# A change to a kernel

A Trainium2 kernel in raw Bass. Each change is traced through the code before it is run; then its result is given, and at the end why.

## The kernel

This version passes the check below. Parts that the changes do not touch are left out, as marked.

~~~python
from contextlib import ExitStack
import concourse.bass as bass
from concourse import mybir
ALU = mybir.AluOpType
ACT = mybir.ActivationFunctionType
F32 = mybir.dt.float32
BF16 = mybir.dt.bfloat16
F32R = mybir.dt.float32r
P = 128
C = 64
HC = 4
GR = 4
DI = 32
NS = 16
H = W = 56
HW = H * W
HALF = W // 2
PIX = H * HALF
KW = 9
# ... lines 20 to 37 stand in the diff
def columns(pack):
    at, out = 0, {}
    for name, n in pack:
        out[name] = (at, at + n)
        at += n
    return out, at
def build(nc, x, pack_a, pack_c, pack_d, pack_s, out):
    N = x.shape[0]
    PAIRS = N // 2
# ... lines 47 to 49 left out
    T = 448
    TR = T // W
    KT = HW // T
    ST = 2 * KT
    UN = 4 * GR
    GRP = N // 2
    CH = GRP // 2
    assert CH % 2 == 0
    ca, na = columns(PACK_A)
    cc, ncc = columns(PACK_C)
    cd, nd = columns(PACK_D)
# ... lines 61 to 66 stand in the diff
            return ctx.enter_context(nc.semaphore(name))
        def sb(stack, name, shape, dt=F32):
            return stack.enter_context(nc.sbuf_tensor(name, shape, dt))
        ps = ctx.enter_context(nc.psum_tensor("ps", [P, 8, 512], F32))
        bn = sb(ctx, "bn", [P, 24])
# ... lines 72 to 75 left out
            xparts = sb(m, "xparts", [P, 2, 2, HALF + 1, W + 2], F32R)
            yin = sb(m, "yin", [P, 2, PIX])
            yout = sb(m, "yout", [P, 2, PIX])
            stats = sb(m, "stats", [P, N * QT, 6])
        with ExitStack() as m:
# ... lines 81 to 88 stand in the diff
            xres = sb(m, "xres", [P, T])
            xcen = sb(m, "xcen", [P, T])
            xsq = sb(m, "xsq", [P, T])
            xvar = sb(m, "xvar", [P, T])
            xrstd = sb(m, "xrstd", [P, T])
# ... lines 94 to 99 left out
            dexp = sb(m, "dexp", [P, T])
            dln = sb(m, "dln", [P, T])
            dw = sb(m, "dw", [P, T])
            dq = sb(m, "dq", [P, T])
# ... lines 104 to 114 stand in the diff
            otile = sb(m, "otile", [P, 2, TR, HALF + 1])
        with ExitStack() as m:
            wd = sb(m, "wd", [P, nd])
            ws = sb(m, "ws", [P, ns])
            rmix = sb(m, "rmix", [P, 9, C + 1])
# ... lines 120 to 123 left out
            R = sb(m, "R", [P, GRP, PIX])
            pv = sb(m, "pv", [P, 2, 4, CH, HALF + 2 * PADS])
        phase_done = sem("phase_done")
        pack_in = sem("pack_in")
# ... lines 128 to 130 left out
        def conv_sems(s):
            return {n: sem(f"{s}_{n}") for n in (
                "weights_ready", "in_loaded0", "in_loaded1", "padded", "high", "split",
# ... lines 134 to 137 left out
        pads_zeroed = sem("pads_zeroed")
        S = {n: sem("c_" + n) for n in (
            "gates", "zeroed", "prep", "wdt_mm", "ready", "ln_loaded", "x_summed", "x_relu", "centred",
            "squared", "var_copied", "rstd", "scaled", "xn_ready",
# ... lines 142 to 149 stand in the diff
        def vec_a(i):
            return wa[:, ca["vecs"][0] + i:ca["vecs"][0] + i + 1]
        def vec_c(i):
            return wc[:, cc["vecs"][0] + i:cc["vecs"][0] + i + 1]
# ... lines 154 to 159 left out
        def conv_pe(pe, s, layer):
            pe.wait_ge(s["weights_ready"], 1)
            with pe.Fori(0, PAIRS) as i:
                for b in range(2):
                    pe.wait_ge(s["split"], i * 2 + (b + 1))
                    for q in range(QT):
                        pe.wait_ge(s["psum_free"], i * 8 + b * QT + q + 1)
                        for kx in range(3):
                            for ab in range(2):
                                for part in range(2):
                                    mm = pe.matmul(ps[:, b * QT + q, 0:QN], signs[:, layer, kx * 2 + ab, :],
                                                   xparts[:, b, part, q * QR + ab:q * QR + ab + QR, kx:kx + W],
                                                   start=(kx + ab + part == 0), stop=(kx + ab + part == 4))
# ... lines 173 to 178 left out
        def split_low(v, s, n, b):
            v.wait_ge(s["high"], n + 1)
            v.tensor_tensor(xparts[:, b, 1, :, :], xpad[:, b, :, :], xparts[:, b, 0, :, :].bitcast(F32), ALU.subtract)\
                .then_inc(s["split"], 1)
        def conv_dve(v, s, ready, i, b, last=False):
            n = i * 2 + b
            for q in range(QT):
# ... lines 186 to 192 left out
                v.tensor_copy(yout[:, b, q * QN:(q + 1) * QN], ps[:, b * QT + q, 0:QN]).then_inc(s["out_ready"], 1)
                v.bn_stats(stats[:, i * 8 + (b * QT + q), :], ps[:, b * QT + q, 0:QN]).then_inc(s["psum_free"], 1)
# ... lines 195 to 202 left out
        def batch_stats(v, s, g0, scale, shift):
# ... lines 204 to 213 left out
            step(v.tensor_copy(col(4, 2), ps[:, 0, 0:2]))
# ... lines 215 to 221 left out
            step(v.tensor_tensor(col(scale), vec_a(g0), col(8), ALU.mult))
            step(v.scalar_tensor_tensor(col(shift), col(scale), col(6), vec_a(g0 + 1), ALU.mult, ALU.add))
        def rstd_act(a, s):
# ... lines 225 to 227 left out
            a.activation(col(8), col(14), ACT.Exp, scale=-0.5).then_inc(s["stat_rstd"], 1)
        def halves_pe(pe, s):
            pe.wait_ge(s["stat_mean"], 1)
            pe.matmul(ps[:, 0, 0:2], wa[:, ca["halves"][0]:ca["halves"][1]], col(2, 2),
# ... lines 232 to 234 left out
        assert len(UB) == ST
        BC = ["bc0", "bc1"]
        AHEAD = [(n, k) for k in range(6) for n in ("lnc", "lnv")] + [(n, 0) for n in ["u", "z", "dt"] + BC] + \
            [(n, 1) for n in ("u", "z", "dt")]
        BASE = len(AHEAD)
        AT = {}
        for t in range(ST):
            for name in TASKS:
                if not name.startswith("ln") or t == 0 or t >= 8:
# ... lines 244 to 257 stand in the diff
                self.tile = p * ST + t
                self.next = p * ST + (t + 1)
                self.next_u = UB[(t + 1) % ST]
                self.par = (t + 1) % 2
                ft = (t + 2) % ST
                self.far = p * ST + (t + 2)
                self.far_s, self.far_k, self.far_u = ft // KT, ft % KT, UB[ft]
                self.far_xn = (p + (t + 2) // ST) * KT + ft % KT + 1
                self.has_ln = t == 0 or t >= 8
                self.ln = p * KT + 6 if t == 0 else p * KT + (KT + t - 8)
                self.ln_k = 6 if t == 0 else t - 8
                self.ln_pair = p if t == 0 else (p + 1) % PAIRS
                self.ln_out = p * ST if t == 0 else p * ST + t
            def tmp(self, name):
                i = AT[(self.t, name)]
                return self.p * TMP + (i + BASE), (i + BASE) % 2
            def two_back(self, name):
                order = [n for n in TASKS if not n.startswith("ln") or self.has_ln]
                i = order.index(name) - 2
                if i < 0:
                    return order[i], self.next - 1 if order[i].startswith("bc") else self.far - 1
                back = order[i]
                return back, self.next if back.startswith("bc") else self.ln if back.startswith("ln") else self.far
        class Ahead:
            def __init__(self, k):
                self.k, self.ahead = k, True
                self.par, self.next, self.next_u = 0, 0, 0
                self.far, self.far_s, self.far_k, self.far_u, self.far_xn = k, 0, k, UB[k], k + 1
                self.ln, self.ln_k, self.ln_pair, self.ln_out = k, k, 0, 0
            def tmp(self, name):
                i = AHEAD.index((name, self.k))
                return i, i % 2
            def two_back(self, name):
                i = AHEAD.index((name, self.k)) - 2
                return AHEAD[i] if i >= 0 else None
        def wait_bank(pe, st, name):
            back = st.two_back(name)
            if back is None:
                return
            back, n = back
            if back.startswith("bc"):
                pe.wait_ge(S["bc_ready"], n * 2 + int(back[2:]) + 1)
            elif back.startswith("ln"):
                pe.wait_ge(S["squared" if back == "lnc" else "var_copied"], n + 1)
            elif back == "z":
                pe.wait_ge(S["sz_ready"], n + 2)
            else:
                pe.wait_ge(S[{"u": "u_ready", "dt": "d_relu"}[back]], n + 1)
        def tmp_pe(pe, st, name, emit):
            n, bank = st.tmp(name)
            wait_bank(pe, st, name)
            emit(ps[:, TMP_BANK + bank, 0:T]).then_inc(S["tmp_done"], 1)
# ... lines 310 to 340 left out
        def act_task(a, st, name):
            n, bank = st.tmp(name)
            src = ps[:, TMP_BANK + bank, 0:T]
            a.wait_ge(S["tmp_done"], n + 1)
            if name == "u":
                if not st.ahead:
                    a.wait_ge(S["y_gated"], st.tile + 2)
                a.activation(u[:, st.far_u, :], src, ACT.Silu, bias=vec_c(2)).then_inc(S["u_ready"], 1)
            elif name == "z":
                a.activation(sz[:, st.far_u, :], src, ACT.Silu).then_inc(S["sz_ready"], 1)
            elif name == "dt":
                if not st.ahead or st.k:
                    a.wait_ge(S["delta"], st.far)
                a.activation(dabs[:, :], src, ACT.Abs, bias=vec_c(3)).then_inc(S["d_abs"], 1)
                a.activation(drelu[:, :], src, ACT.Relu, bias=vec_c(3)).then_inc(S["d_relu"], 1)
                a.wait_ge(S["d_abs"], st.far + 1)
                a.activation(dexp[:, :], dabs[:, :], ACT.Exp, scale=-1.0).then_inc(S["d_exp"], 1)
# ... lines 358 to 362 left out
            elif name.startswith("bc"):
                if not st.ahead:
                    a.wait_ge(S["prod_done"], st.tile * UN + UN)
                a.copy(bsp[:, st.par, int(name[2:]), :], src).then_inc(S["bc_ready"], 1)
            elif name == "lnc":
                if not (st.ahead and st.k == 0):
                    a.wait_ge(S["scaled"], st.ln)
                a.copy(xcen[:, :], src).then_inc(S["centred"], 1)
                a.activation(xsq[:, :], src, ACT.Square).then_inc(S["squared"], 1)
            else:
                a.activation(xvar[:, :], src, ACT.Ln, bias=vec_c(5)).then_inc(S["var_copied"], 1)
                a.wait_ge(S["var_copied"], st.ln + 1)
                a.activation(xrstd[:, :], xvar[:, :], ACT.Exp, scale=-0.5).then_inc(S["rstd"], 1)
        def ln_load(sp, st):
            if not (st.ahead and st.k == 0):
                sp.wait_ge(S["x_summed"], st.ln)
            a = st.ln_k * T
            for dst, src in ((lnx, x), (lny, y2)):
                v = src.rearrange("(g n) c h w -> g (n c) (h w)", n=2)
                sp.dma_start(dst[:, :], v[st.ln_pair, :, a:a + T]).then_inc(S["ln_loaded"], 16)
        def ln_sum(v, st):
            v.wait_ge(S["ln_loaded"], (st.ln + 1) * 32)
            if not (st.ahead and st.k == 0):
# ... lines 386 to 388 left out
        def ln_relu(a, st):
            a.wait_ge(S["x_summed"], st.ln + 1)
            if not (st.ahead and st.k == 0):
                a.wait_ge(S["centred"], st.ln)
            a.activation(xres[:, :], xsum[:, :], ACT.Relu, bias=col(SHIFT2)).then_inc(S["x_relu"], 1)
        def ln_scale(v, st):
            v.wait_ge(S["rstd"], st.ln + 1)
            if not (st.ahead and st.k == 0):
# ... lines 397 to 399 left out
        def ln_shift(a, st):
            a.wait_ge(S["scaled"], st.ln + 1)
            if not st.ahead:
                a.wait_ge(S["out_mm"], st.ln_out + 2)
            k = st.ln_k * T + 3
            a.activation(xn[:, k:k + T], xg[:, :], ACT.Identity, bias=vec_c(1)).then_inc(S["xn_ready"], 1)
        def delta_log(g, st):
            if not st.ahead:
                g.wait_ge(S["delta"], st.next)
            g.wait_ge(S["d_q"], st.next + 1)
            g.tensor_tensor(ds2[:, :], dexp[:, :], dq[:, :], ALU.subtract).then_inc(S["d_s2"], 1)
            g.wait_ge(S["d_s2"], st.next + 1)
            g.tensor_tensor(ds1[:, :], dln[:, :], ds2[:, :], ALU.add).then_inc(S["d_s1"], 1)
        def delta_min(v, st):
            v.wait_ge(S["d_s1"], st.next + 1)
# ... lines 415 to 422 stand in the diff
            g.wait_ge(S["u_ready"], st.next + 1)
            g.tensor_tensor(dlt[:, 1, :], dlt[:, 0, :], u[:, st.next_u, :], ALU.mult).then_inc(S["delta_u"], 1)
        def cast_part(a, st, part):
            if part == 0:
# ... lines 427 to 484 stand in the diff
            v.wait_ge(S["exp_done"], n + 3)
# ... lines 486 to 492 stand in the diff
            n = st.tile * UN + j
            g.wait_ge(S["scan_done"], n + 9)
            if j == 0:
                g.wait_ge(S["bc_ready"], st.tile * 2 + 2)
            if j % GR == 0:
                g.wait_ge(S["y_summed"], st.tile * 4 + j // GR + 3)
            g.tensor_tensor(prod[:, j % 8, :], hs[:, j, :], bsp[:, st.t % 2, 1, :], ALU.mult)\
                .then_inc(S["prod_done"], 1)
        def sum_states(pe, tile, b, ub=None):
            if b == 0:
                pe.wait_ge(S["y_gated"], tile + 2)
                pe.wait_ge(S["out_evac"], tile * 2 + 3)
                pe.matmul(ps[:, Y_BANK, 0:T], wcs("skip", 0, P), u[:, ub, :], start=True, stop=False)
            for grp in range(GR):
                pe.wait_ge(S["prod_done"], tile * UN + b * GR + grp + 17)
                mm = pe.matmul(ps[DI * grp:DI * (grp + 1), Y_BANK, 0:T], wcs("reduce_n", b, DI),
                               prod[:, (b * GR + grp) % 8, :], start=False, stop=(b == 3))
            mm.then_inc(S["y_summed"], 1)
        def gate(v, tile, ub):
            v.wait_ge(S["y_summed"], tile * 4 + 8)
            v.wait_ge(S["out_mm"], tile + 2)
            v.wait_ge(S["sz_ready"], tile + 2)
            v.tensor_tensor(yg[:, :], ps[:, Y_BANK, 0:T], sz[:, ub, :], ALU.mult).then_inc(S["y_gated"], 1)
        def project_out(pe, tile, s, k):
            pe.wait_ge(S["y_gated"], tile + 3)
            pe.wait_ge(S["out_evac"], tile * 2 + 3)
            for odd, lo in ((1, 0), (0, C)):
                o = ps[lo:lo + C, O_BANK, 0:T // 2]
                pe.matmul(o, wcs("proj_out", 0, C), yg[:, odd:T:2], start=True, stop=False)
                mm = pe.matmul(o, wcs("residual", s, C), xn[:, 3 + k * T + odd:3 + k * T + T:2], start=False, stop=True)
            mm.then_inc(S["out_mm"], 1)
        def evacuate(a, tile, par, n_before):
            a.wait_ge(S["out_mm"], tile + 3)
            a.wait_ge(S[f"out_stored{par}"], n_before * 16 + 16)
            for half, slot in ((0, 1), (1, 0)):
                src = ps[C * half:C * half + C, O_BANK, 0:T // 2].rearrange("p (r j) -> p r j", j=HALF)
                a.copy(otile[C * half:C * half + C, par, :, slot:slot + HALF], src).then_inc(S["out_evac"], 1)
        def store(sp, tile, par, img, k):
            sp.wait_ge(S["out_evac"], tile * 2 + 5)
            sp.dma_start(x3[img, :, k * TR:(k + 1) * TR, :], otile[:, par, :, :]).then_inc(S[f"out_stored{par}"], 16)
        def ended(p, t):
            tile = p * ST + (t - 1)
            tt = (t - 1) % ST
            par = tt % 2
            before = p * KT + (t // 2 if par else (t - 1) // 2)
            img = (p * 2 + (N - 1)) % N if t == 0 else p * 2 + tt // KT
# ... lines 539 to 542 left out
        def scan_loops(e, body, columns_start=lambda: None):
            for d in range(4):
                lo, hi = steps_of(d)
# ... lines 546 to 566 left out
        def _(sp):
            sp.dma_start(wa[:, :], pack_a).then_inc(pack_in, 16)
            sp.wait_ge(pads_zeroed, 1)
            def load_x(i, b):
                im = i * 2 + b
                rows = x[im].rearrange("c (r two) w -> c r two w", two=2)
                sp.dma_start(xpad[0:C, b, 1:HALF + 1, 1:W + 1], rows[:, :, 1, :]).then_inc(sa[f"in_loaded{b}"], 16)
                sp.dma_start(xpad[C:P, b, 0:HALF, 1:W + 1], rows[:, :, 0, :]).then_inc(sa[f"in_loaded{b}"], 16)
            load_x(0, 0)
            load_x(0, 1)
            with sp.Fori(0, PAIRS - 1) as i:
                for b in range(2):
                    sp.wait_ge(sa["split"], i * 2 + (b + 1))
# ... lines 580 to 584 left out
                for b in range(2):
                    sp.wait_ge(sbm["padded"], i * 4 + (b + 1) * 2)
                    sp.dma_start(yin[:, b, :], y1[i * 2 + (2 + b)]).then_inc(sbm[f"in_loaded{b}"], 16)
            barrier(sp, 2)
            sp.dma_start(wc[:, :], pack_c).then_inc(pack_in, 16)
# ... lines 590 to 604 stand in the diff
            sp.wait_ge(S["out_stored0"], (before + 1) * 16)
            barrier(sp, 3)
            sp.dma_start(wd[:, :], pack_d).then_inc(pack_in, 16)
            sp.dma_start(ws[:, :], pack_s).then_inc(pack_in, 16)
            sp.wait_ge(D["zeroed"], 1)
# ... lines 610 to 614 left out
        def _(pe):
# ... lines 616 to 622 left out
            pe.matmul(ps[:, 0, 0:P], wcs("dt_rows", 0, P)[0:HC, :], wcs("dt_rows", 1, P)[0:HC, :],
                      start=True, stop=True).then_inc(S["wdt_mm"], 1)
            pe.wait_ge(S["ready"], 4)
            for k in range(6):
                st = Ahead(k)
                pe_task(pe, st, "lnc")
                pe_task(pe, st, "lnv")
            st = Ahead(0)
# ... lines 631 to 634 left out
            st = Ahead(1)
            for k in range(4):
                conv_tap(pe, st, k)
            pe_task(pe, st, "z")
# ... lines 639 to 656 stand in the diff
                            elif name == "last3":
                                sum_states(pe, tile, 3)
                            elif name.startswith("sum"):
                                sum_states(pe, st.tile, int(name[3:]), UB[t])
                            elif name.startswith("tap"):
                                conv_tap(pe, st, int(name[3:]))
                            elif st.has_ln or not name.startswith("ln"):
                                pe_task(pe, st, name)
            tile, ub, s, k, par, before, img = ended(PAIRS, 0)
# ... lines 666 to 670 left out
            for tap in range(9):
                mm = pe.matmul(ps[:, tap // 5, (tap % 5) * (C + 1):(tap % 5 + 1) * (C + 1)],
# ... lines 673 to 677 left out
            for tap in range(9):
                for half in range(2):
                    pe.matmul(ps[C * half:C * half + C, 2 + tap // 5, (tap % 5) * C:(tap % 5 + 1) * C],
                              rmix[:, tap, 0:C], w3, start=True, stop=True)
            for half in range(2):
                o = slice(C * half, C * half + C)
                pe.matmul(ps[o, 4, 0:9], w3, rmix[:, :, C:C + 1].rearrange("p a b -> p (a b)"), start=True, stop=True)
                pe.matmul(ps[o, 5, 0:1], w3, wd[:, cd["b2"][0]:cd["b2"][1]], start=True, stop=False)
                mm = pe.matmul(ps[o, 5, 0:1], wd[:, cd["b3"][0]:cd["b3"][1]], wd[:, cd["ones"][0]:cd["ones"][1]],
# ... lines 687 to 689 left out
            with pe.Fori(0, 2) as g:
                for ch in range(2):
                    pe.wait_ge(D[f"row{ch}"], g * 220 + 1)
                pe.sem_inc(D["gates"], 1)
# ... lines 694 to 715 left out
                def columns_start():
                    for ch in range(2):
                        pe.wait_ge(D[f"copied{ch}"], g * COPIES + 85)
                    pe.sem_inc(D["gates"], 1)
                scan_loops(pe, body, columns_start)
        @block.scalar
        def _(a):
# ... lines 723 to 737 left out
            def norm(i, b, first):
                a.wait_ge(sbm[f"in_loaded{b}"], (i + 1) * 16)
                if not first:
                    a.wait_ge(sbm["split"], i * 2 + (b - 1))
                for half, slot in ((0, 1), (1, 0)):
                    o = slice(C * half, C * half + C)
                    a.activation(xpad[o, b, slot:slot + HALF, 1:W + 1],
                                 yin[o, b, :].rearrange("p (r w) -> p r w", w=W), ACT.Relu,
                                 bias=bn[o, SHIFT1:SHIFT1 + 1], scale=bn[o, SCALE1:SCALE1 + 1]).then_inc(sbm["padded"], 1)
            def put(i, b):
                a.wait_ge(sbm["out_ready"], i * 8 + (b + 1) * QT)
                rows = y2[i * 2 + b].rearrange("c (r two) w -> c r two w", two=2)
                for half, odd in ((0, 1), (1, 0)):
                    a.dma_start(rows[:, :, odd, :], yout[C * half:C * half + C, b, :].rearrange("p (r w) -> p r w", w=W))\
# ... lines 752 to 766 left out
            a.activation(nega[:, :], wcs("a_log", 0, UN), ACT.Exp).then_inc(S["prep"], 1)
            a.wait_ge(S["prep"], 1)
            a.activation(nega[:, :], nega[:, :], ACT.Copy, scale=-1.0).then_inc(S["ready"], 1)
            a.wait_ge(S["ready"], 4)
            for k in range(6):
                st = Ahead(k)
                ln_relu(a, st)
                act_task(a, st, "lnc")
                act_task(a, st, "lnv")
                ln_shift(a, st)
            for k in range(2):
                st = Ahead(k)
                a.preload_act_table_set("silu_and_others")
                act_task(a, st, "u")
                act_task(a, st, "z")
                a.preload_act_table_set("natural_log_exp_and_others")
                act_task(a, st, "dt")
# ... lines 784 to 791 stand in the diff
                for t in range(ST):
                    st = Step(p, t)
                    tile, ub, s, k, par, before, img = ended(p, t)
                    for j in range(UN):
                        decay(a, *unit(st, j + LEAD["decay"]))
                        for name in ACT_AT.get(j, ()):
                            if name == "silu":
                                a.preload_act_table_set("silu_and_others")
                            elif name == "exp":
                                a.preload_act_table_set("natural_log_exp_and_others")
                            elif name.startswith("cast"):
                                cast_part(a, st, int(name[4]))
                            elif name == "evacuate":
                                evacuate(a, tile, par, before)
                            elif name == "relu":
                                if st.has_ln:
                                    ln_relu(a, st)
                            elif name == "shift":
                                if st.has_ln:
                                    ln_shift(a, st)
                            elif st.has_ln or not name.startswith("ln"):
                                act_task(a, st, name)
            tile, ub, s, k, par, before, img = ended(PAIRS, 0)
            evacuate(a, tile, par, before)
            barrier(a, 3)
            with a.Fori(0, 2) as g:
                for ch in range(2):
                    a.wait_ge(D["evacuated"], (g + 1) * GRP * QT + 8)
                    a.copy(pv[:, ch, 0, :, PADS:PADS + HALF], R[:, ch * CH:(ch + 1) * CH, 0:HALF])\
                        .then_inc(D[f"copied{ch}"], 1)
                def body(d, m, mi, half):
                    r = position(d, m)
                    for ch in range(2):
                        im = slice(ch * CH, (ch + 1) * CH)
                        new = pv[:, ch, mi % 4, :, PADS:PADS + HALF]
                        if d == 0:
                            a.wait_ge(D[f"row{ch}"], g * 220 + m + 1)
                            a.copy(R[:, im, bass.ds(r * HALF, HALF)], new).then_inc(D[f"copied{ch}"], 1)
# ... lines 830 to 848 left out
                        if mi == 110:
                            a.wait_ge(D[f"copied{ch}"], g * COPIES + 56 + 28)
                            src = R[:, im, :].rearrange("p n (j w) -> p n j w", w=W)
                            a.copy(pv[:, ch, 3, :, PADS:PADS + HALF], src[:, :, :, 0]).then_inc(D[f"copied{ch}"], 1)
                scan_loops(a, body)
                for ch in range(2):
                    a.wait_ge(D[f"copied{ch}"], (g + 1) * COPIES)
                    a.sem_inc(D["gates"], 1)
                    with a.Fori(0, CH) as n:
                        for half in range(2):
                            rows = out[g * GRP + n + ch * CH].rearrange("c (r two) w -> c r two w", two=2)
                            a.dma_start(rows[:, :, 1 - half, :],
                                        R[C * half:C * half + C, n + ch * CH, :].rearrange("p (r w) -> p r w", w=W))\
# ... lines 862 to 865 left out
        def _(v):
            v.memset(xpad[:, :, :, :], 0.0).then_inc(pads_zeroed, 1)
            v.sem_inc(sa["psum_free"], 8)
            v.sem_inc(sbm["psum_free"], 8)
            for b in range(2):
                v.sem_inc(sa[f"stored{b}"], 16)
                v.sem_inc(sbm[f"stored{b}"], 16)
            v.sem_inc(sa["conv_done"], 4)
            v.sem_inc(sbm["conv_done"], 4)
# ... lines 875 to 883 left out
            v.memset(hs[:, :, :], 0.0).then_inc(S["ready"], 1)
            v.wait_ge(pack_in, 32)
            for s in range(2):
                for k in range(4):
                    ins = v.tensor_tensor(wtap[:, s, k, :], wcs("conv_in", s, P), wcs("taps", k, P), ALU.mult)
            v.tensor_copy(seld[:, :, :], wc[:, cc["select_d"][0]:cc["select_d"][1]].rearrange("p (b m) -> p b m", m=P))
            v.wait_ge(S["wdt_mm"], 1)
            v.tensor_copy(wdt[:, :], ps[:, 0, 0:P]).then_inc(S["ready"], 1)
            v.wait_ge(S["ready"], 4)
            v.sem_inc(S["exp_done"], 2)
# ... lines 894 to 900 stand in the diff
            for k in range(6):
                st = Ahead(k)
                ln_sum(v, st)
                ln_scale(v, st)
            st = Ahead(0)
            delta_min(v, st)
            for part in range(2):
                rest_of(v, st, part)
            for j in range(LEAD["drive"]):
                drive(v, Step(0, 0), j)
            with v.Fori(0, PAIRS) as p:
                for t in range(ST):
                    st = Step(p, t)
                    tile, ub, s, k, par, before, img = ended(p, t)
                    for j in range(UN):
                        drive(v, *unit(st, j + LEAD["drive"]))
                        scan(v, st, j)
# ... lines 918 to 927 stand in the diff
                            elif st.has_ln:
                                ln_scale(v, st)
            tile, ub, s, k, par, before, img = ended(PAIRS, 0)
            gate(v, tile, ub)
            barrier(v, 3)
            v.memset(xpad3[:, :, :, :], 0.0).then_inc(D["zeroed"], 1)
            v.sem_inc(D["conv_done"], 8)
            v.sem_inc(D["stored0"], 16)
            v.sem_inc(D["stored1"], 16)
            v.sem_inc(D["row0"], 1)
            v.sem_inc(D["row1"], 1)
# ... lines 939 to 946 left out
            step(v.tensor_copy(rmix[:, 0:5, :], ps[:, 0, 0:5 * (C + 1)].rearrange("p (t c) -> p t c", c=C + 1)))
            step(v.tensor_copy(rmix[:, 5:9, :], ps[:, 1, 0:4 * (C + 1)].rearrange("p (t c) -> p t c", c=C + 1)))
            v.wait_ge(D["prep_mm"], 2)
            lo, hi = slice(0, C), slice(C, P)
            def tap(part, ky, kx):
                i = ky * 3 + kx
                return ps[part, 2 + i // 5, (i % 5) * C:(i % 5 + 1) * C]
            ident = wd[:, cd["ident"][0]:cd["ident"][1]]
            for ky in range(3):
                for ab, kin, kout, kx in ((0, lo, hi, 0), (0, hi, lo, 0), (0, hi, hi, 1),
                                          (1, lo, lo, 1), (1, lo, hi, 2), (1, hi, lo, 2)):
# ... lines 958 to 979 left out
            v.sem_inc(D["evacuated"], 8)
            v.sem_inc(D["bias_ready"], 1)
            bm = bmap[:, :, :].rearrange("p h j -> p (h j)")
            with v.Fori(0, 2) as g:
                for ch in range(2):
                    v.wait_ge(D[f"stored{ch}"], g * CH * 32 + 16)
                    v.sem_inc(D["gates"], 1)
# ... lines 987 to 1018 left out
                def columns_start():
                    for ch in range(2):
                        v.wait_ge(D[f"copied{ch}"], g * COPIES + 85)
                    v.sem_inc(D["gates"], 1)
                scan_loops(v, body, columns_start)
        @block.gpsimd
        def _(g):
# ... lines 1026 to 1044 left out
def pack(np, parts, layout):
    cols, n = columns(layout)
    out = np.zeros((P, n), np.float32)
    for name, a in parts.items():
        lo, hi = cols[name]
        out[:a.shape[0], lo:hi] = a.reshape(a.shape[0], hi - lo)
    return out
def pair_blocks(np, w, rows):
    o = np.zeros((2, C, 3, 2, 2, C), np.float32)
# ... lines 1054 to 1056 left out
    return o.reshape(P, 6 * P)
def scan_blocks(np, k):
    o = np.zeros((2, C, KS, 2, C), np.float32)
# ... lines 1060 to 1065 left out
    return o.reshape(P, KS * P)
def lay_out(np, a):
    eye = np.eye(C, dtype=np.float32)
    two = lambda v: np.concatenate([v, v])[:, None]
    c1, c2 = a["L0_conv_w1"].transpose(2, 3, 1, 0), a["L0_conv_w2"].transpose(2, 3, 1, 0)
    pa = pack(np, {
        "conv1": pair_blocks(np, c1, 0), "conv2": pair_blocks(np, c2, 0),
        "halves": np.tile(eye / 2, (2, 2)),
        "vecs": np.concatenate([two(a[f"L0_conv_{n}"]) for n in ("gamma1", "beta1", "gamma2", "beta2")]
# ... lines 1075 to 1106 stand in the diff
    mean = block.reshape(P, P)
    res = np.zeros((2, C, 2, C), np.float32)
    for s in range(2):
        res[s, :, s] = eye
    pc = pack(np, {
        "conv_in": conv_in.reshape(P, 2 * P), "gate_in": gate_in.reshape(P, 2 * P),
        "taps": np.broadcast_to(place(a["L1_conv_conv_w"]).T.reshape(1, 4 * P), (P, 4 * P)),
        "skip": np.diag(place(a["L1_conv_D"])), "spread_bc": bc.reshape(P, 2 * P), "select_d": sel_d.reshape(96, 4 * P), "reduce_n": red.reshape(P, 4 * DI),
        "proj_out": out_w.reshape(P, C), "residual": res.reshape(P, 2 * C),
        "centre": np.eye(P, dtype=np.float32) - mean, "average": mean, "dt_rows": dtr.reshape(HC, 2 * P),
# ... lines 1117 to 1123 stand in the diff
    pd = pack(np, {
        "w1b1": np.concatenate([a["L2_conv_W1"].reshape(P, C), a["L2_conv_b1"].reshape(P, 1)], 1),
        "w2": w2.reshape(P, 9 * P), "w3": a["L2_conv_W3"].transpose(0, 2, 1).reshape(P, C),
        "ident": np.tile(eye, (2, 1)), "b3": a["L2_conv_b3"], "ones": np.ones((P, 1), np.float32),
        "b2": a["L2_conv_b2"].reshape(P, 1)}, PACK_D)
    psc = pack(np, {"scan": np.concatenate([scan_blocks(np, a[f"L3_conv_k_{n}"]) for n in ("td", "dt", "lr", "rl")], 1)},
               PACK_S)
    return {"x": np.ascontiguousarray(a["x"]), "pack_a": pa, "pack_c": pc, "pack_d": pd, "pack_s": psc}
def kernel(**inputs):
# ... lines 1133 to 1138 left out
    aps = [nc.dram_tensor(f"in_{n}", v.shape, _mybir.dt.float32, kind="ExternalInput").ap() for n, v in arrays.items()]
    out = nc.dram_tensor("out_0", arrays["x"].shape, _mybir.dt.float32, kind="ExternalOutput").ap()
# ... lines 1141 to 1143 left out
~~~

## The check

Each version is built for the chip and then run in the instruction-level simulator with its race detector on. The run must end, and the outputs must be finite and agree with the reference within bounds. A version can fail by a data race, a semaphore race, a deadlock, NaN or inf, wrong values, a read of memory that it has not written, or a refusal by the build. The simulator fills memory that was never written with NaN and refuses most reads of bytes that still belong to an earlier tile.

## Change 1, to the kernel above

~~~diff
--- before.py
+++ after.py
@@ -20,18 +20,20 @@
 KS = 5
 PADS = 2
 EPS = 1e-5
-PE_AT = {0: ["bc0", "last3"], 3: ["bc1"], 5: ["project", "lnc"], 8: ["sum0", "lnv"], 10: ["tap0", "tap2"],
-         12: ["tap1"], 13: ["tap3", "sum1", "z", "dt"], 14: ["sum2"]}
-ACT_AT = {1: ["bc0"], 2: ["relu"], 4: ["bc1"], 5: ["cast0"], 6: ["evacuate"], 7: ["cast1"], 8: ["lnc"], 11: ["lnv"],
-          12: ["shift"], 14: ["silu", "u", "z", "exp"], 15: ["dt"]}
-DVE_AT = {0: ["add_x"], 3: ["min", "gate"], 6: ["rest0"], 8: ["rest1"], 10: ["scale"]}
-POOL_AT = {0: ["delta_log", "delta_u"]}
-LEAD = {"du": 2, "delta": 3, "decay": 2, "drive": 1}
+PE_AT = {1: ["last3"], 2: ["bc0"], 3: ["bc1"], 5: ["project", "lnc"], 7: ["sum0", "lnv", "tap0"], 8: ["tap1"],
+         9: ["tap2", "tap3"], 10: ["z"], 11: ["sum1", "dt"], 14: ["sum2"]}
+ACT_AT = {5: ["bc0"], 6: ["bc1"], 7: ["relu"], 8: ["cast0"], 9: ["lnc"], 10: ["evacuate"], 11: ["lnv", "cast1"],
+          13: ["shift"], 14: ["silu", "u", "z", "exp"], 15: ["dt"]}
+DVE_AT = {2: ["min"], 3: ["add_x", "gate"], 6: ["rest0"], 8: ["rest1"], 9: ["scale"]}
+POOL_AT = {0: ["delta_log"], 2: ["delta_u"]}
+SP_AT = {5: ["copy"], 7: ["part0"], 9: ["part1"], 10: ["part2"], 11: ["store"]}
+LEAD = {"du": 3, "decay": 4, "drive": 1}
 TASKS = [{"tap0": "u"}.get(n, n) for j in range(16) for n in PE_AT.get(j, ())
          if n[:2] in ("bc", "ln", "z", "dt") or n == "tap0"]
+SLOTS = 8
 PACK_A = [("conv1", 6 * P), ("conv2", 6 * P), ("halves", P), ("vecs", 5)]
-PACK_C = [("conv_in", 2 * P), ("gate_in", 2 * P), ("taps", 4 * P), ("spread_bc", 2 * P),
-          ("select_d", 4 * P), ("reduce_n", 4 * DI), ("skip", P), ("proj_out", C), ("residual", 2 * C),
+PACK_C = [("conv_in", 2 * P), ("gate_in", 2 * P), ("taps", 4 * P), ("spread_bc", 2 * P), ("select_d", 4 * P),
+          ("reduce_n", 4 * DI), ("skip", P), ("proj_out", C), ("residual", 2 * C),
           ("centre", P), ("average", P), ("dt_rows", 2 * P), ("vecs", 6), ("a_log", 16)]
 PACK_D = [("w1b1", C + 1), ("w2", 9 * P), ("w3", C), ("ident", C), ("b3", C), ("ones", 1), ("b2", 1)]
 PACK_S = [("scan", 4 * KS * P)]
@@ -61,6 +63,7 @@
     cs, ns = columns(PACK_S)
     y1 = nc.dram_tensor("y1_pairs", (N, P, PIX), F32, kind="Internal").ap()
     y2 = nc.dram_tensor("y2_nchw", (N, C, H, W), F32, kind="Internal").ap()
+    copies = nc.dram_tensor("delta_copy", (2, P, T), F32, kind="Internal").ap()
     x3 = nc.dram_tensor("x3_column_pairs", (N, P, H, HALF + 1), F32, kind="Internal").ap()
     with ExitStack() as ctx:
         def sem(name):
@@ -81,8 +84,8 @@
             wc = sb(m, "wc", [P, ncc])
             wtap = sb(m, "wtap", [P, 2, 4, P])
             wdt = sb(m, "wdt", [P, P])
+            nega = sb(m, "nega", [P, UN])
             seld = sb(m, "seld", [P, 4, P], BF16)
-            nega = sb(m, "nega", [P, UN])
             lnx = sb(m, "lnx", [P, T])
             lny = sb(m, "lny", [P, T])
             xsum = sb(m, "xsum", [P, T])
@@ -104,11 +107,11 @@
             ds1 = sb(m, "ds1", [P, T])
             ds2 = sb(m, "ds2", [P, T])
             dlt = sb(m, "dlt", [P, 2, T])
-            rest = sb(m, "rest", [P, 2, T])
-            parts = sb(m, "parts", [P, 2, 3, T], BF16)
-            stack = sb(m, "stack", [96, 2, 2, GR, T], BF16)
+            rest = sb(m, "rest", [P, T])
+            parts = sb(m, "parts", [P, 3, T], BF16)
+            stack = sb(m, "stack", [96, 2, GR, T], BF16)
             bsp = sb(m, "bsp", [P, 2, 2, T])
-            da = sb(m, "da", [P, 8, T])
+            da = sb(m, "da", [P, SLOTS, T])
             hs = sb(m, "hs", [P, UN, T])
             prod = sb(m, "prod", [P, 8, T])
             yg = sb(m, "yg", [P, T])
@@ -142,8 +145,9 @@
             "tmp_done", "u_ready", "sz_ready", "d_abs", "d_relu", "d_exp", "d_ln", "d_w", "d_q",
             "d_s1", "d_s2", "d_min", "delta", "delta_u",
             "cast", "rest", "split", "stacked",
-            "bc_ready", "d_spread", "du_spread", "exp_done", "dbu_done", "scan_done", "prod_done",
+            "dlt_stored", "bc_ready", "du_spread", "exp_done", "dbu_done", "scan_done", "prod_done",
             "y_summed", "y_gated", "out_mm", "out_evac", "out_stored0", "out_stored1")}
+        spread_in = [sem(f"c_spread_in{i}") for i in range(SLOTS)]
         D = {n: sem("d_" + n) for n in (
             "loaded0", "loaded1", "zeroed", "gates", "prep_mm", "prep_v", "bias_ready", "conv_done", "evacuated",
             "mm0", "mm1", "row0", "row1", "copied0", "copied1", "stored0", "stored1")}
@@ -244,14 +248,7 @@
                     AT[(t, name)] = len(AT)
         TMP = len(AT)
         assert TMP % 2 == 0
-        D_BANK, DU_BANK, TMP_BANK, Y_BANK, O_BANK = 0, 2, 5, 7, 7
-        ROUND = ST * UN
-        def du_bank(st, j):
-            return DU_BANK + (st.t * UN + j) % 3
-        def du_bank_back(st, j):
-            i = st.t * UN + j
-            back = [m for m in range(i - 5, i) if (m % ROUND) % 3 == i % 3]
-            return i - back[-1]
+        DU_BANK, TMP_BANK, Y_BANK, O_BANK = 0, 5, 7, 7
         class Step:
             def __init__(self, p, t):
                 self.p, self.t, self.ahead = p, t, False
@@ -415,8 +412,8 @@
             v.tensor_tensor(ds1[:, :], ds1[:, :], dexp[:, :], ALU.min).then_inc(S["d_min"], 1)
         def delta_times_u(g, st):
             if not st.ahead:
+                g.wait_ge(S["dlt_stored"], st.next * 16)
                 g.wait_ge(S["split"], st.next)
-                g.wait_ge(S["delta_u"], st.next)
             g.wait_ge(S["d_min"], st.next + 1)
             g.tensor_tensor(dlt[:, 0, :], ds1[:, :], drelu[:, :], ALU.add).then_inc(S["delta"], 1)
             g.wait_ge(S["delta"], st.next + 1)
@@ -427,58 +424,59 @@
                 a.wait_ge(S["delta_u"], st.next + 1)
                 if not st.ahead:
                     a.wait_ge(S["stacked"], st.next * 192)
-                src = dlt[:, :, :]
+                src = dlt[:, 1, :]
             else:
                 a.wait_ge(S["rest"], st.next + 1)
-                src = rest[:, :, :]
-            a.copy(parts[:, :, part, :], src).then_inc(S["cast"], 1)
+                src = rest[:, :]
+            a.copy(parts[:, part, :], src).then_inc(S["cast"], 1)
         def rest_of(v, st, part):
             v.wait_ge(S["cast"], st.next * 2 + part + 1)
             if part == 0:
-                v.tensor_tensor(rest[:, :, :], dlt[:, :, :], parts[:, :, 0, :], ALU.subtract).then_inc(S["rest"], 1)
+                v.tensor_tensor(rest[:, :], dlt[:, 1, :], parts[:, 0, :], ALU.subtract).then_inc(S["rest"], 1)
             else:
-                v.tensor_tensor(parts[:, :, 2, :], rest[:, :, :], parts[:, :, 1, :], ALU.subtract)\
-                    .then_inc(S["split"], 1)
-        def stack_parts(sp, st):
-            if not st.ahead:
+                v.tensor_tensor(parts[:, 2, :], rest[:, :], parts[:, 1, :], ALU.subtract).then_inc(S["split"], 1)
+        def stack_part(sp, st, part):
+            if not st.ahead and part == 0:
                 sp.wait_ge(S["du_spread"], (st.next - 1) * UN + 1)
                 sp.sem_inc(S["gates"], 1)
-            for part in range(3):
-                if part < 2:
-                    sp.wait_ge(S["cast"], st.next * 2 + (part + 1))
-                else:
-                    sp.wait_ge(S["split"], st.next + 1)
-                for grp in range(GR):
-                    sp.dma_start(stack[DI * part:DI * (part + 1), st.par, :, grp, :],
-                                 parts[DI * grp:DI * (grp + 1), :, part, :]).then_inc(S["stacked"], 16)
+            if part < 2:
+                sp.wait_ge(S["cast"], st.next * 2 + (part + 1))
+            else:
+                sp.wait_ge(S["split"], st.next + 1)
+            for grp in range(GR):
+                sp.dma_start(stack[DI * part:DI * (part + 1), st.par, grp, :],
+                             parts[DI * grp:DI * (grp + 1), part, :]).then_inc(S["stacked"], 16)
+        def copy_delta(sp, st):
+            sp.wait_ge(S["delta"], st.next + 1)
+            sp.dma_start(copies[st.par], dlt[:, 0, :]).then_inc(S["dlt_stored"], 16)
+        def load_spread(sp, st, j):
+            b, grp = j // GR, j % GR
+            if j == 0:
+                sp.wait_ge(S["dlt_stored"], st.tile * 16 + 16)
+                sp.sem_inc(S["gates"], 1)
+            sp.wait_ge(S["scan_done"], st.tile * UN + j + 1)
+            lo = DI * grp + 8 * b
+            src = copies[st.t % 2, lo:lo + 8].partition_broadcast(NS)
+            sp.dma_start(da[:, j % SLOTS, :], src).then_inc(spread_in[j % SLOTS], 16)
         def unit(st, j):
             return (st, j) if j < UN else (Step(st.p, st.t + 1) if st.t + 1 < ST else Step(st.p + 1, 0), j - UN)
-        def spread_delta(pe, st, j):
-            b, grp = j // GR, j % GR
-            if j == 0:
-                pe.wait_ge(S["stacked"], (st.tile + 1) * 192)
-            pe.wait_ge(S["exp_done"], st.tile * UN + j + 1)
-            pe.matmul(ps[:, D_BANK + j % 2, 0:T], seld[0:96, b, :], stack[:, st.t % 2, 0, grp, :],
-                      start=True, stop=True).then_inc(S["d_spread"], 1)
         def spread_du(pe, st, j):
             b, grp = j // GR, j % GR
             if j == 0:
                 pe.wait_ge(S["stacked"], (st.tile + 1) * 192)
-            pe.wait_ge(S["scan_done"], st.tile * UN + (j + 9 - du_bank_back(st, j)))
-            pe.matmul(ps[:, du_bank(st, j), 0:T], seld[0:96, b, :], stack[:, st.t % 2, 1, grp, :],
+            pe.wait_ge(S["scan_done"], st.tile * UN + j + 5)
+            pe.matmul(ps[:, DU_BANK + j % 4, 0:T], seld[0:96, b, :], stack[:, st.t % 2, grp, :],
                       start=True, stop=True).then_inc(S["du_spread"], 1)
         def decay(a, st, j):
-            n = st.tile * UN + j
-            a.wait_ge(S["d_spread"], n + 2)
-            a.wait_ge(S["scan_done"], n + 1)
-            a.activation(da[:, j % 8, :], ps[:, D_BANK + j % 2, 0:T], ACT.Exp, scale=nega[:, j:j + 1])\
+            a.wait_ge(spread_in[j % SLOTS], st.tile * (UN // SLOTS * 16) + (j // SLOTS + 1) * 16)
+            a.activation(da[:, j % SLOTS, :], da[:, j % SLOTS, :], ACT.Exp, scale=nega[:, j:j + 1])\
                 .then_inc(S["exp_done"], 1)
         def drive(v, st, j):
             n = st.tile * UN + j
             v.wait_ge(S["du_spread"], n + 2)
             if j == 0:
                 v.wait_ge(S["bc_ready"], st.tile * 2 + 1)
-            du = ps[:, du_bank(st, j), 0:T]
+            du = ps[:, DU_BANK + j % 4, 0:T]
             v.tensor_tensor(du, du, bsp[:, st.t % 2, 0, :], ALU.mult).then_inc(S["dbu_done"], 1)
         def scan(v, st, j):
             n = st.tile * UN + j
@@ -486,7 +484,7 @@
             v.wait_ge(S["dbu_done"], n + 3)
             v.wait_ge(S["prod_done"], n + 1)
             first = st.t % KT == 0
-            v.tensor_tensor_scan(hs[:, j, :], da[:, j % 8, :], ps[:, du_bank(st, j), 0:T],
+            v.tensor_tensor_scan(hs[:, j, :], da[:, j % SLOTS, :], ps[:, DU_BANK + j % 4, 0:T],
                                  0.0 if first else hs[:, j, T - 1:T], ALU.mult, ALU.add)\
                 .then_inc(S["scan_done"], 1)
         def times_c(g, st, j):
@@ -590,15 +588,26 @@
             for k in range(6):
                 ln_load(sp, Ahead(k))
             st = Ahead(0)
-            stack_parts(sp, st)
+            copy_delta(sp, st)
+            for j in range(SLOTS):
+                load_spread(sp, Step(0, 0), j)
+            for part in range(3):
+                stack_part(sp, st, part)
             with sp.Fori(0, PAIRS) as p:
                 for t in range(ST):
                     st = Step(p, t)
                     tile, ub, s, k, par, before, img = ended(p, t)
                     if st.has_ln:
                         ln_load(sp, st)
-                    stack_parts(sp, st)
-                    store(sp, tile, par, img, k)
+                    for j in range(UN):
+                        load_spread(sp, *unit(st, j + SLOTS))
+                        for name in SP_AT.get(j, ()):
+                            if name == "copy":
+                                copy_delta(sp, st)
+                            elif name == "store":
+                                store(sp, tile, par, img, k)
+                            else:
+                                stack_part(sp, st, int(name[4:]))
             tile, ub, s, k, par, before, img = ended(PAIRS, 0)
             store(sp, tile, par, N - 1, k)
             sp.wait_ge(S["out_stored1"], (before + 2) * 16)
@@ -639,18 +648,14 @@
             pe_task(pe, st, "dt")
             for b in range(3):
                 sum_states(pe, -1, b, UB[-1])
-            for j in range(max(LEAD["delta"], LEAD["du"])):
-                if j < LEAD["du"]:
-                    spread_du(pe, Step(0, 0), j)
-                if j < LEAD["delta"]:
-                    spread_delta(pe, Step(0, 0), j)
+            for j in range(LEAD["du"]):
+                spread_du(pe, Step(0, 0), j)
             with pe.Fori(0, PAIRS) as p:
                 for t in range(ST):
                     st = Step(p, t)
                     tile, ub, s, k, par, before, img = ended(p, t)
                     for j in range(UN):
                         spread_du(pe, *unit(st, j + LEAD["du"]))
-                        spread_delta(pe, *unit(st, j + LEAD["delta"]))
                         for name in PE_AT.get(j, ()):
                             if name == "project":
                                 project_out(pe, tile, s, k)
@@ -784,8 +789,9 @@
                 if k == 0:
                     for name in BC:
                         act_task(a, st, name)
-                    for part in range(2):
-                        cast_part(a, st, part)
+            st = Ahead(0)
+            for part in range(2):
+                cast_part(a, st, part)
             for j in range(LEAD["decay"]):
                 decay(a, Step(0, 0), j)
             with a.Fori(0, PAIRS) as p:
@@ -894,7 +900,7 @@
             v.sem_inc(S["dbu_done"], 2)
             v.sem_inc(S["scan_done"], 8)
             v.sem_inc(S["prod_done"], 16)
-            for name in ("d_spread", "du_spread", "y_gated", "out_mm", "sz_ready", "out_evac"):
+            for name in ("du_spread", "y_gated", "out_mm", "sz_ready", "out_evac"):
                 v.sem_inc(S[name], 1)
             for par in range(2):
                 v.sem_inc(S[f"out_stored{par}"], 16)
@@ -918,10 +924,10 @@
                         for name in DVE_AT.get(j, ()):
                             if name == "min":
                                 delta_min(v, st)
+                            elif name == "gate":
+                                gate(v, tile, ub)
                             elif name.startswith("rest"):
                                 rest_of(v, st, int(name[4]))
-                            elif name == "gate":
-                                gate(v, tile, ub)
                             elif name == "add_x":
                                 if st.has_ln:
                                     ln_sum(v, st)
@@ -1075,32 +1081,32 @@
                                + [np.full((P, 1), EPS, np.float32)], 1)}, PACK_A)
     ip = a["L1_conv_in_proj_w"]
     cm = C // HC
-    n8 = DI // GR
-    by_group = lambda v: v.reshape((GR, n8) + v.shape[1:])
-    conv_in, gate_in = (np.zeros((2, HC, cm, 2, GR, HC, n8), np.float32) for _ in range(2))
-    out_w = np.zeros((GR, HC, n8, HC, cm), np.float32)
-    bc = np.zeros((GR, HC, n8, 2, HC, 2, NS), np.float32)
-    dtr = np.zeros((HC, 2, GR, HC, n8), np.float32)
+    by_group = lambda v: v.reshape((GR, 4, 2) + v.shape[1:])
+    conv_in, gate_in = (np.zeros((2, HC, cm, 2, GR, 4, HC, 2), np.float32) for _ in range(2))
+    out_w = np.zeros((GR, 4, HC, 2, HC, cm), np.float32)
+    bc = np.zeros((GR, 4, HC, 2, 2, NS, HC, 2), np.float32)
+    dtr = np.zeros((HC, 2, GR, 4, HC, 2), np.float32)
     xp = a["L1_conv_x_proj_w"]
     for c in range(HC):
         for s in range(2):
-            conv_in[s, c, :, s, :, c, :] = by_group(ip[:DI]).transpose(2, 0, 1)
-            gate_in[s, c, :, s, :, c, :] = by_group(ip[DI:]).transpose(2, 0, 1)
-        out_w[:, c, :, c, :] = by_group(np.ascontiguousarray(a["L1_conv_out_proj_w"].T))
+            conv_in[s, c, :, s, :, :, c] = by_group(ip[:DI]).transpose(3, 0, 1, 2)
+            gate_in[s, c, :, s, :, :, c] = by_group(ip[DI:]).transpose(3, 0, 1, 2)
+        out_w[:, :, c, :, c, :] = by_group(np.ascontiguousarray(a["L1_conv_out_proj_w"].T))
         for i in range(2):
-            bc[:, c, :, i, c] = by_group(np.ascontiguousarray(xp[1 + NS * i:1 + NS * (i + 1)].T))[:, :, None, :]
-        dtr[c, 0, :, c] = by_group(xp[0])
-        dtr[c, 1, :, c] = by_group(a["L1_conv_dt_proj_w"][:, 0])
-    place = lambda v: np.broadcast_to(by_group(v)[:, None], (GR, HC, n8) + v.shape[1:]).reshape((P,) + v.shape[1:])
+            bc[:, :, c, :, i, :, c] = by_group(np.ascontiguousarray(xp[1 + NS * i:1 + NS * (i + 1)].T))[..., None]
+        dtr[c, 0, :, :, c] = by_group(xp[0])
+        dtr[c, 1, :, :, c] = by_group(a["L1_conv_dt_proj_w"][:, 0])
+    place = lambda v: np.broadcast_to(by_group(v)[:, :, None], (GR, 4, HC, 2) + v.shape[1:]).reshape((P,) + v.shape[1:])
     four = lambda v: place(v)[:, None]
-    sel_d = np.zeros((3, HC, n8, 4, HC, 2, NS), np.float32)
-    red = np.zeros((HC, 2, NS, 4, HC, n8), np.float32)
+    red = np.zeros((NS, HC, 2, 4, 4, HC, 2), np.float32)
+    sel_d = np.zeros((3, 4, HC, 2, 4, NS, HC, 2), np.float32)
     for b in range(4):
         for c in range(HC):
             for k in range(2):
-                sel_d[:, c, 2 * b + k, b, c, k, :] = 1
-                red[c, k, :, b, c, 2 * b + k] = 1
-    al = a["L1_conv_A_log"].reshape(GR, 4, 2, NS).transpose(2, 3, 1, 0).reshape(2 * NS, 16)
+                red[:, c, k, b, b, c, k] = 1
+                sel_d[:, b, c, k, b, :, c, k] = 1
+    al = a["L1_conv_A_log"].reshape(GR, 4, 2, NS).transpose(3, 2, 1, 0)
+    al = np.broadcast_to(al[:, None], (NS, HC, 2, 4, GR)).reshape(P, 16)
     block = np.zeros((2, C, 2, C), np.float32)
     for s in range(2):
         block[s, :, s] = 1 / C
@@ -1117,7 +1123,7 @@
         "vecs": np.concatenate([two(a["L1_conv_ln_g"]), two(a["L1_conv_ln_b"]), four(a["L1_conv_conv_b"]),
                                 four(a["L1_conv_dt_proj_b"]), np.full((P, 1), -1, np.float32),
                                 np.full((P, 1), EPS, np.float32)], 1),
-        "a_log": np.tile(al, (HC, 1))}, PACK_C)
+        "a_log": al}, PACK_C)
     w2 = np.zeros((32, 4, 9, 32, 4), np.float32)
     for g in range(32):
         w2[g, :, :, g, :] = a["L2_conv_W2"][g].transpose(1, 2, 3, 0).reshape(4, 9, 4)
~~~

### Trace

1. Hunks in order.
- Schedules: PE, ACT, DVE and POOL tables move. `SP_AT` and `SLOTS = 8` appear. `LEAD` becomes du 3, decay 4, drive 1.
- DRAM: `copies` (2, P, T). SBUF: `rest`, `parts` and `stack` lose the delta half, and `da` keeps 8 slots.
- Semaphores: `d_spread` goes, `dlt_stored` and eight `spread_in` come.
- PSUM: D banks go, and du uses banks 0 to 3.
- Delta path: `delta_times_u`, `cast_part`, `rest_of`, `stack_part`, `copy_delta`, `load_spread`, `spread_du`, `decay`, `drive`, `scan`.
- Loops: SP and PE prologues and bodies, the ACT prologue, the DVE initial increments and the DVE body.
- Host packs: channel and state order change.

2. Sizes. HW = 3136, T = 448, KT = 7, ST = 14, UN = 16. `rest` loses 1792 bytes, `parts` 2688 and `stack` 7168 per partition, so space shrinks.

3. Is the task order still consistent with the two TMP banks? `TASKS` becomes bc0, bc1, lnc, lnv, u, z, dt, the same order as before. TMP = 7*7 + 7*5 = 84, even. The taps run at j = 7 to 9 with no other TMP task between tap0 and tap3. Closed.

4. du banks. `scan_done` starts at 8, so scan n leaves n+9. `spread_du` waits for n+5, which is scan n-4, the last user of bank j%4. At n = 0, 1, 2 the waits are 5, 6, 7, already met. UN is a multiple of 4, so tile 15→16 keeps the rotation. Bank 4 is idle, and TMP and Y stay at 5, 6 and 7.

5. `da` slots. `load_spread` waits `scan_done` ≥ n+1, which is scan n-8 done. The DMA for n = 0..7 needs 1..8, already met. `decay` waits `spread_in[j % SLOTS]` ≥ tile*32 + (j//8+1)*16: n = 0 gives 16, n = 8 gives 32, n = 16 gives 48. Within the stream, one slot never has two loads in flight, because scan n-8 followed its exp, which had waited for the load. The Trainium skill's DMA page wants one semaphore per in-flight slot, and this has it.

6. `copies`. `copy_delta` writes `copies[(t+1)%2]` for tile next at j = 5. SP has by then waited for the scan of unit 5 of this tile, so every load of the tile before was consumed. The loads of next begin at j = 8 with `dlt_stored` ≥ (next+1)*16, exactly what the copy reaches. The prologue writes and reads index 0. ST is even, so parity holds across pairs.

7. Is the removed `delta_u` wait missed? `split` ≥ next follows rest1, rest0 and cast0, and cast0 waited for `delta_u` ≥ next. Plane 0 is additionally held by `dlt_stored` ≥ next*16. The earlier readers and writers are covered.

8. `parts` and `stack`. Twelve DMAs give 192 per tile. cast0 waits next*192. Part 0 waits `du_spread` ≥ tile*16+1, and du n leaves n+2, so this is the last du of the tile before, the last reader of that parity. Parts 1 and 2 follow on SP. Closed.

9. Can the new leads deadlock? PE j = 7 `sum0` waits for `evacuate`, at ACT j = 10. ACT there needs decay 14, hence load 14 (SP j = 6), hence scan 6. PE has already issued du up to 10. PE j = 11 `dt` waits for ACT u at j = 14, which needs next-tile load 2 (SP j = 10) and scan 10; du 14 is issued. DVE rest1 at j = 8 waits for ACT cast1 at j = 11: decay 15 needs scan 7. DVE scale at j = 9 waits for lnv at ACT j = 11, the same bound. SP part0 at j = 7 waits for ACT j = 8, which needs load 12. SP part2 at j = 10 waits for rest1. PE du of next 0 at j = 13 waits for that. No cycle appears.

10. Bank 7 and xn. `project_out` waits for the gate, `sum0` for the evacuation, and `evacuate` for `out_mm`. `ln_shift` waits `out_mm` ≥ tile+2, the residual read of the tile before. Earlier taps need xn columns finished in earlier steps. Closed.

11. Packs. The row of delta is grp*32 + b*8 + c*2 + k, and `lo = DI * grp + 8 * b`. The broadcast puts the state outermost, so partition = n*8 + c*2 + k, which matches `sel_d`, `red`, `bc` and `al`. Column b*4+grp of `al` equals j. `conv_in` receives (cm, 4, 4, 2) on both sides. The source of the broadcast DMA covers 16*8*448 elements against [128, 448]; the Trainium skill does not say whether the builder insists on equal ranks. The element order agrees.

12. What about the end of the phase? In the last step (tile 14*PAIRS-1) `load_spread(sp, *unit(st, j + SLOTS))` issues next-tile units 0..7 at j = 8..15. Their source is valid, since `copy_delta` ran. ACT with lead 4 decays only next-tile units 0..3, at j = 12..15. So `spread_in[0]` to `spread_in[3]` are waited for, and slots 4 to 7 have loads nobody waits for.

13. Does anything else cover them? SP then runs `store(...)`, waits `out_stored1` and `out_stored0`, and enters `barrier(sp, 3)`. Those semaphores belong to other DMAs. `spread_in` is a new name, so no unchanged line can wait on it, and the diff uses it only in `load_spread` and `decay`. The Trainium skill's page on DMA says completion is not FIFO per issuing engine and that two DMAs through one queue are not ordered. The barrier body is not printed; a handshake that SP reaches does not by itself wait for a DMA. The final `stacked` and `dlt_stored` DMAs, by contrast, are waited for, by `spread_du` and `load_spread` at next j = 0.

14. Are those bytes reused? `da` lies in the stack that closes before wd, ws, rmix and `R` are placed. A rough sum puts `da` near 90 to 105 KB per partition: packs 16 KB, xn 12.5 KB, u and sz, about twenty T-wide tiles, stack and bsp. `R` takes GRP*6272 bytes. N is not printed; splitting into two groups suggests N = 32 and about 100 KB, beginning after wd (5.6 KB), ws (10 KB) and the tiles left out. `R` or `pv` then very probably covers slots 4 to 7, and phase 4 writes them with no wait on the four loads' own semaphores.

15. Weighing. The steady stream, the waits and the packs hold. The one open place is the tail: four DMA writes into `da` slots 4 to 7 have no wait on their own semaphores, and the next phase places other tensors there. On time alone they land long before, since the last store comes later, but no printed wait names their semaphores. The forecast is a data race reported between a spread load and a phase 4 write. The leftover doubt is whether the detector treats one queue as ordered, and whether the addresses meet.

Verdict before the run: it fails with a data race (chance of passing: 42 in 100).

### Result

The version passed the check. It also gave the right result on a Trainium2 chip.

## Why change 1 passed

A near version deadlocked:

~~~text
DeadlockException: Deadlock detected!
simulate(): machine quiescent with 8 timeline(s) still parked — deadlock:
  Core 0: DVE waits for SP, SP waits for DVE.
  The program has branches, so an instruction said to be still to come may never run.
  Core 0: DVE is stuck at I-8102 (RegisterAlu, just before kernel.py:384): c_ln_loaded (Sem140) is 192 and must be >= 224. SP I-217 (DMACopy, kernel.py:379) would add 16, but comes 3 instructions after I-205, where SP is stuck; 13 more instructions would add to it.
[cut]
~~~

From that version to this one:

~~~diff
--- before.py
+++ after.py
@@ -21,15 +21,15 @@
 PADS = 2
 EPS = 1e-5
-PE_AT = {0: ["bc0", "last3"], 3: ["bc1"], 5: ["project", "lnc"], 8: ["sum0", "lnv"], 10: ["tap0", "tap2"],
-         12: ["tap1"], 13: ["tap3", "sum1", "z", "dt"], 14: ["sum2"]}
-ACT_AT = {1: ["bc0"], 2: ["relu"], 4: ["bc1"], 5: ["cast0"], 6: ["evacuate"], 7: ["cast1"], 8: ["lnc"], 11: ["lnv"],
-          12: ["shift"], 14: ["silu", "u", "z", "exp"], 15: ["dt"]}
-DVE_AT = {0: ["add_x"], 3: ["min", "gate"], 6: ["rest0"], 8: ["rest1"], 10: ["scale"]}
-POOL_AT = {0: ["delta_log", "delta_u"]}
-SP_AT = {6: ["copy"], 8: ["part0"], 10: ["part1"], 11: ["part2"], 13: ["store"]}
+PE_AT = {1: ["last3"], 2: ["bc0"], 3: ["bc1"], 5: ["project", "lnc"], 7: ["sum0", "lnv", "tap0"], 8: ["tap1"],
+         9: ["tap2", "tap3"], 10: ["z"], 11: ["sum1", "dt"], 14: ["sum2"]}
+ACT_AT = {5: ["bc0"], 6: ["bc1"], 7: ["relu"], 8: ["cast0"], 9: ["lnc"], 10: ["evacuate"], 11: ["lnv", "cast1"],
+          13: ["shift"], 14: ["silu", "u", "z", "exp"], 15: ["dt"]}
+DVE_AT = {2: ["min"], 3: ["add_x", "gate"], 6: ["rest0"], 8: ["rest1"], 9: ["scale"]}
+POOL_AT = {0: ["delta_log"], 2: ["delta_u"]}
+SP_AT = {5: ["copy"], 7: ["part0"], 9: ["part1"], 10: ["part2"], 11: ["store"]}
 LEAD = {"du": 3, "decay": 4, "drive": 1}
-SLOTS = 8
 TASKS = [{"tap0": "u"}.get(n, n) for j in range(16) for n in PE_AT.get(j, ())
          if n[:2] in ("bc", "ln", "z", "dt") or n == "tap0"]
+SLOTS = 8
 PACK_A = [("conv1", 6 * P), ("conv2", 6 * P), ("halves", P), ("vecs", 5)]
 PACK_C = [("conv_in", 2 * P), ("gate_in", 2 * P), ("taps", 4 * P), ("spread_bc", 2 * P), ("select_d", 4 * P),
@@ -598,7 +598,7 @@
                     st = Step(p, t)
                     tile, ub, s, k, par, before, img = ended(p, t)
+                    if st.has_ln:
+                        ln_load(sp, st)
                     for j in range(UN):
-                        if j == 2 and st.has_ln:
-                            ln_load(sp, st)
                         load_spread(sp, *unit(st, j + SLOTS))
                         for name in SP_AT.get(j, ()):
~~~

The easiest place to break was SP. Change 1 puts `load_spread` waits on the queue that also issues `ln_load`, while DVE both runs the scans and waits in `ln_sum`.

In the near version `add_x` stands at DVE j = 0 and `ln_load` at SP j = 2. In tile 0, `st.ln` is 6, so DVE, after scan 0, waits for (6+1)*32 = 224. The six prologue loads gave 192, as the message says. SP passes unit 8, since scan 0 brings `scan_done` to 9. At j = 1 unit 9 needs 10, which is scan 1, behind the stuck `add_x`. The message does not name the wait at I-205; this one is likely, with the `ln_load` DMA I-217 behind it.

This version issues `ln_load(sp, st)` before `for j in range(UN)`. The last `load_spread` before it, next-tile unit 7, needs only scan 15 of the tile before, which DVE finishes first. Its own wait, `x_summed` ≥ `st.ln`, needs only earlier sums. `add_x` also moved to j = 3, after scan 3; by the printed waits either edit alone breaks this cycle (not run).

The rule comes from the code and message: an in-order queue must issue a load before any wait that needs work behind that load's consumer.

The trace in hindsight. Steps 12 to 14 produced the forecast. They are right that no printed line waits on the own semaphores of the last loads of `da` slots 4 to 7. They then assumed an overlap: step 14 says "`R` or `pv` then very probably covers slots 4 to 7" from a guessed N and a rough sum. Neither the address overlap nor the detector's view of that queue was established, so this supported a doubt, not the leading verdict. The passing run reported no race. The pass alone does not prove the chip orders those loads; what covers them is the wait on `out_stored1` for the final store, a later DMA of the same queue, on the same engines: by the DMA page each engine's increment lands only after its earlier writes.

Step 9 asked the deadlock question but never visited `add_x`, the nearest real risk, and still ended "No cycle appears". The printed `if st.has_ln: ln_load(sp, st)` ahead of the j loop, with `DVE_AT` 3, would have closed it: the load needs scan 15 of the tile before, the sum comes after scan 3. The cycles step 9 did trace recount correctly, as do the waits in steps 4 to 8.

To carry over. When slot-refill waits on scans are added to a queue that also issues other loads, check each such load's place against the point where the scanning engine waits for it. An unwaited tail DMA supports a forecast of a data race only once the later tensor's addresses are shown to overlap and no later DMA of the same queue, on the same engines, has been waited for in full: by the DMA page each engine's increment lands only after its earlier writes.
